# A change to a kernel

A Trainium2 kernel in Tile for eight cores. Each change is traced through the code before it is run; then its result is given, and at the end why.

## The inputs

From the reference program:

~~~python
kernel_name = 'mk_xattn_ffn_d1_seqx_r4_42dba7'
~~~

The reference program's inputs, by name, type and shape, before any split over the cores:

~~~text
x: bfloat16 [4, 512, 512]
ctx_2048: bfloat16 [4, 512, 512]
L0_xattn_q_w: bfloat16 [512, 2048]
L0_xattn_q_b: bfloat16 [2048]
L0_xattn_k_w: bfloat16 [512, 2048]
L0_xattn_k_b: bfloat16 [2048]
L0_xattn_v_w: bfloat16 [512, 2048]
L0_xattn_v_b: bfloat16 [2048]
L0_xattn_ki_w: bfloat16 [512, 2048]
L0_xattn_ki_b: bfloat16 [2048]
L0_xattn_vi_w: bfloat16 [512, 2048]
L0_xattn_vi_b: bfloat16 [2048]
L0_xattn_o_w: bfloat16 [2048, 512]
L0_xattn_o_b: bfloat16 [512]
L0_xattn_nq_s: bfloat16 [2048]
L0_xattn_nkt_s: bfloat16 [2048]
L0_xattn_nki_s: bfloat16 [2048]
L0_ffn_w1: bfloat16 [1408, 512]
L0_ffn_w2: bfloat16 [512, 1408]
L0_ffn_w3: bfloat16 [1408, 512]
~~~

## The kernel

This version passes the check below.

~~~python
import math
from contextlib import ExitStack
import concourse.bass as bass
import concourse.tile as tile
from concourse import mybir
from concourse.libnrt import (
    PhysicalAddress,
    get_dma_mask_from_physical,
    logical_to_physical_core_id,
)
BF = mybir.dt.bfloat16
F32 = mybir.dt.float32
ALU = mybir.AluOpType
ACT = mybir.ActivationFunctionType
AX = mybir.AxisListType
ET = mybir.EngineType
P = 128
NH = 8
MAGIC = 12582912.0
SAFE = 76.0
GROUP = [list(range(8))]
def input_shard_spec():
    pair = ("core_a", "core_b")
    every = ("core_a", "core_b", "hbm")
    spec = {
        "x": (pair, None, None),
        "ctx_2048": (pair, None, None),
        "L0_xattn_o_w": ("hbm", None),
        "L0_ffn_w1": (every, None),
        "L0_ffn_w3": (every, None),
        "L0_ffn_w2": (every, None),
    }
    for n in ("q", "k", "v", "ki", "vi"):
        spec[f"L0_xattn_{n}_w"] = (None, "hbm")
        spec[f"L0_xattn_{n}_b"] = ("hbm",)
    for n in ("nq_s", "nkt_s", "nki_s"):
        spec[f"L0_xattn_{n}"] = ("hbm",)
    return spec
def _target(arm, rank):
    base = arm.logical - arm.logical % 8
    phys = logical_to_physical_core_id(base + rank, arm.node_id_4)
    pa = PhysicalAddress.from_phys(phys, node_id=arm.node_id_4)
    return pa, get_dma_mask_from_physical(int(arm) % 128, phys)
def kernel(tc, ins, outs):
    nc = tc.nc
    with ExitStack() as es:
        _body(tc, nc, ins, outs[0], es)
def _body(tc, nc, ins, out, es):
    x = ins["x"]
    ctx = ins["ctx_2048"]
    W = {n: ins[f"L0_xattn_{n}_w"] for n in ("q", "k", "v", "ki", "vi", "o")}
    w1, w2, w3 = ins["L0_ffn_w1"], ins["L0_ffn_w2"], ins["L0_ffn_w3"]
    hh = nc.sync.partition_id() & 1
    cp = es.enter_context(tc.sbuf_pool(name="const", bufs=1))
    wp = es.enter_context(tc.sbuf_pool(name="work", bufs=2))
    absr = cp.tile([1, 8, 4], F32, name="absr")
    wall = cp.tile([P, 8, 2112], BF, name="wall")
    ssr = cp.tile([P, 8], F32, name="ssr")
    colr = cp.tile([P, 4], F32, name="colr")
    por = [cp.tile([P, 512], F32, name=f"por{i}") for i in range(2)]
    fin = [cp.tile([P, 7, 256], BF, name=f"fin{i}") for i in range(4)]
    es.enter_context(tc.manual_schedule(engines={ET.PE, ET.Activation, ET.DVE, ET.Pool}))
    ones = cp.tile([P, P], BF, name="ones")
    nc.vector.memset(ones[:], 1.0)
    zeros = cp.tile([P, 64], BF, name="zeros")
    nc.vector.memset(zeros[:], 0.0)
    ident = cp.tile([P, P], BF, name="ident")
    nc.gpsimd.memset(ident[:], 0.0)
    nc.gpsimd.affine_select(
        out=ident[:], in_=ident[:], compare_op=ALU.not_equal, fill=1.0,
        base=0, pattern=[[-1, P]], channel_multiplier=1)
    onesf = cp.tile([P, P], F32, name="onesf")
    nc.vector.memset(onesf[:], 1.0)
    epsb = cp.tile([P, 4], F32, name="epsb")
    nc.vector.memset(epsb[:, 0:1], 1e-5)
    nc.vector.memset(epsb[:, 1:2], 2048 * 1e-6)
    nc.vector.memset(epsb[:, 2:3], math.log(2048.0 / math.sqrt(128.0)))
    nc.vector.memset(epsb[:, 3:4], -MAGIC)
    mhalf = cp.tile([P, 1], F32, name="mhalf")
    nc.vector.memset(mhalf[:], -0.5)
    ind = cp.tile([P, 4, 2], BF, name="ind")
    nc.vector.memset(ind[:, 0:2, 0:1], 1.0)
    nc.vector.memset(ind[:, 0:2, 1:2], 0.0)
    nc.vector.memset(ind[:, 2:4, 0:1], 0.0)
    nc.vector.memset(ind[:, 2:4, 1:2], 1.0)
    nc.vector.memset(ind[0:1, 2, 0:1], 1.0)
    nc.vector.memset(ind[0:1, 2, 1:2], 0.0)
    for f in fin[:3]:
        nc.vector.memset(f[:], 0.0)
    nc.scalar.preload_act_table_set("natural_log_exp_and_others")
    vec = cp.tile([64, P], BF, name="vec")
    for i, n in ((2, "ki_b"), (5, "nq_s"), (7, "nki_s"), (1, "k_b"), (6, "nkt_s"),
                 (0, "q_b"), (3, "v_b"), (4, "vi_b")):
        (nc.scalar if i in (2, 5, 7, 1) else nc.gpsimd).dma_start(
            out=vec[8 * i:8 * i + 8, :],
            in_=ins[f"L0_xattn_{n}"].rearrange("(h p) -> h p", p=P))
    cx = cp.tile([P, 4, 512], BF, name="cx", tag="cx")
    for i in range(2):
        nc.sync.dma_start(
            out=cx[:, 2 * i:2 * i + 2, :],
            in_=ctx[0, i * 256:(i + 1) * 256].rearrange("(t p) d -> p t d", p=P))
    wt = {}
    def loadw(n, a, b):
        if n not in wt:
            wt[n] = cp.tile([P, 4, 1024], BF, name=f"w{n}", tag=f"w{n}")
        nc.sync.dma_start(out=wt[n][:, :, a:b], in_=W[n].rearrange("(c p) n -> p c n", p=P)[:, :, a:b])
    xs = cp.tile([P, 4, 512], BF, name="xs")
    for i, off in ((0, hh * 256), (1, 256 - hh * 256)):
        nc.sync.dma_start(
            out=xs[:].rearrange("p (t s) d -> p s t d", s=2)[:, i],
            in_=x[0, bass.ds(off, 256), :].rearrange("(t p) d -> p t d", p=P))
    for a, b in ((0, 256), (256, 512), (512, 1024)):
        loadw("ki", a, b)
        loadw("k", a, b)
    loadw("q", 0, 512)
    loadw("q", 512, 1024)
    n1 = cp.tile([P, 2, 512], BF, name="n1")
    n3 = cp.tile([P, 2, 512], BF, name="n3")
    n2 = cp.tile([64, 1408], BF, name="n2")
    nc.sync.dma_start(out=n1[:, 0, :], in_=w1[0:128, :])
    nc.sync.dma_start(out=n1[0:48, 1, :], in_=w1[128:176, :])
    nc.sync.dma_start(out=n3[:, 0, :], in_=w3[0:128, :])
    nc.sync.dma_start(out=n3[0:48, 1, :], in_=w3[128:176, :])
    nc.sync.dma_start(out=n2[:], in_=w2[:, :])
    for n in ("vi", "v"):
        loadw(n, 0, 512)
        loadw(n, 512, 1024)
    ow = cp.tile([P, NH, 512], BF, name="ow")
    nc.sync.dma_start(out=ow[:], in_=W["o"].rearrange("(h p) n -> p h n", p=P))
    ob = cp.tile([P, 512], BF, name="ob")
    nc.sync.dma_start(out=ob[:], in_=ins["L0_xattn_o_b"][:].partition_broadcast(P))
    kT = cp.tile([P, NH, 512], BF, name="kT", tag="kT")
    qT = cp.tile([P, NH, 512], BF, name="qT")
    aTA = cp.tile([P, NH, 256], BF, name="aTA")
    sso = cp.tile([P, 8], F32, name="sso")
    cT = cp.tile([P, 4, 512], BF, name="cT", tag="cT")
    xT = cp.tile([P, 4, 512], BF, name="xT", tag="xT")
    vA = cp.tile([P, 3, NH, 129], BF, name="vA")
    vM = cp.tile([P, NH, 258], BF, name="vM")
    mean = cp.tile([P, 4], F32, name="mean")
    mean127 = cp.tile([P, 4], F32, name="mean127")
    wr = cp.tile([P, 2112], BF, name="wr")
    wm = cp.tile([P, 2112], BF, name="wm")
    xb = cp.tile([P, 2, 512], F32, name="xb", tag="xn")
    nc.gpsimd.memset(fin[3][:], 0.0)
    nc.gpsimd.memset(vA[:, :, :, 128:129], 1.0)
    nc.gpsimd.memset(vM[:, :, 0:129], 0.0)
    nc.gpsimd.memset(vM[0:1, :, 128:129], 1.0)
    nc.gpsimd.memset(vM[:, :, 257:258], 1.0)
    nc.gpsimd.memset(vM[0:1, :, 257:258], 0.0)
    cc = es.enter_context(tc.collective(
        replica_groups=GROUP,
        shared_outs=[absr[:], wall[:], ssr[:], colr[:]] + [b[:] for b in por + fin],
        sems=10,
    ))
    s_abs, s_w, s_ss, s_col, s_p0, s_p1, *s_fin = cc.sems
    s_po = (s_p0, s_p1)
    def to_pair(buf_out, buf_in, sem):
        for arm in tc.SwitchCoreId([ET.Pool], n=128):
            pa, mask = _target(arm, (arm.logical % 8) ^ 1)
            cc.remote_dma(
                buf_out, buf_in, remote_sem=sem, pid=pa.pnc,
                routing_id=pa.rid, dma_engine_mask=mask,
            )
    def from_pair(buf_out, sem):
        cc.wait_inc(sem, 16, acquire=[buf_out])
    def to_rank0(i, buf_in):
        for arm in tc.SwitchCoreId([ET.Pool], n=128):
            me = arm.logical % 8
            if me:
                pa, mask = _target(arm, 0)
                cc.remote_dma(fin[i][:, me - 1, :], buf_in, remote_sem=s_fin[i], pid=pa.pnc,
                              routing_id=pa.rid, dma_engine_mask=mask)
            else:
                total = sum(
                    bin(get_dma_mask_from_physical(
                        logical_to_physical_core_id(arm.logical + r, arm.node_id_4),
                        int(arm) % 128)).count("1")
                    for r in range(1, 8))
                cc.wait_inc(s_fin[i], total, acquire=[fin[i][:]])
    def stats(src, dst):
        st = wp.tile([P, 6], F32, name="bst")
        nc.vector.bn_stats(st[:], src)
        nc.vector.bn_aggr(dst, st[:])
    with tc.psum_pool(name="ps1", bufs=1, reuse_waits="tile") as pp:
        def bank(name="mm"):
            return pp.tile([P, 512], F32, name=name, tag="mm", bufs=5)
        def tbank(shape, name):
            return pp.tile(shape, BF, name=name, tag="tp", bufs=2)
        def transpose_tokens(src, dst, t, pt, evac=None):
            for c in range(4):
                nc.tensor.transpose(pt[:, c, :], src[:, t, c * P:(c + 1) * P], ident[:])
            evac = evac or (nc.vector.tensor_copy if t % 2 else nc.scalar.copy)
            evac(dst[:, :, t * P:(t + 1) * P], pt[:])
        warm = pp.tile([P, P], F32, name="warm", tag="ss", bufs=1)
        def keep_warm(n):
            for i in range(n):
                nc.tensor.matmul(warm[:], ones[:], ones[:], start=True, stop=True)
        keep_warm(26)
        for t in range(4):
            transpose_tokens(cx, cT, t, pp.tile([P, 4, P], BF, name="ptc", tag="mm", bufs=5))
        keep_warm(14)
        pv = tbank([P, 64], "pv")
        nc.tensor.transpose(pv[:], vec[:], ident[0:64, 0:64])
        vecT = cp.tile([P, 8, 8], F32, name="vecT")
        nc.vector.tensor_copy(vecT[:].rearrange("p a b -> p (a b)"), pv[:])
        QB, KB, KIB = vecT[:, 0], vecT[:, 1], vecT[:, 2]
        vb = cp.tile([P, 8], F32, name="vb")
        bnd = cp.tile([P, 3], BF, name="bnd")
        sk = cp.tile([P, 3, 8], F32, name="sk")
        nc.vector.tensor_mul(sk[:, 0], vecT[:, 5], vecT[:, 7])
        nc.vector.tensor_mul(sk[:, 1], vecT[:, 5], vecT[:, 6])
        nc.vector.tensor_mul(sk[:, 2], sk[:, 1], vecT[:, 1])
        nc.vector.tensor_add(vb[:], vecT[:, 3], vecT[:, 4])
        nc.vector.tensor_reduce(bnd[:, 0:1], sk[:, 0:2].rearrange("p a b -> p (a b)"), AX.X, ALU.max,
                                apply_absolute_value=True)
        xn = cp.tile([P, 4, 512], BF, name="xn", tag="xn")
        mv1 = cp.tile([P, 4, 2], F32, name="mv1")
        rs1 = cp.tile([P, 4], F32, name="rs1")
        sqs = {}
        pss = pp.tile([P, 8, NH], F32, name="pss", tag="ss", bufs=1)
        nc.tensor.matmul(pss[:].rearrange("p t h -> p (t h)"), ones[:], zeros[:], start=True, stop=False, skip_group_check=True)
        def proj_k(h):
            ps = bank()
            hs = slice(h * P, (h + 1) * P)
            for c in range(4):
                nc.tensor.matmul(ps[:, 0:257], wt["ki"][:, c, hs], cT[:, c, 0:257],
                                 start=c == 0, stop=c == 3)
            for c in range(4):
                nc.tensor.matmul(ps[:, 257:512], wt["k"][:, c, hs], cT[:, c, 257:512],
                                 start=c == 0, stop=c == 3)
            sq = wp.tile([P, 512], BF, name="sq", bufs=5)
            nc.scalar.activation(sq[:, 0:257], ps[:, 0:257], ACT.Square, bias=KIB[:, h:h + 1])
            nc.scalar.activation(sq[:, 257:512], ps[:, 257:512], ACT.Square, bias=KB[:, h:h + 1])
            if h < 5:
                nc.scalar.activation(kT[:, h, 257:512], ps[:, 257:512], ACT.Identity,
                                     bias=sk[:, 2, h:h + 1], scale=sk[:, 1, h:h + 1])
            if h == 0:
                for t in range(4):
                    stats(xs[:, t, :], mv1[:, t, :])
            nc.vector.tensor_scalar(kT[:, h, 0:257], ps[:, 0:257], KIB[:, h:h + 1],
                                    sk[:, 0, h:h + 1], ALU.add, ALU.mult)
            if h >= 5:
                nc.vector.tensor_scalar(kT[:, h, 257:512], ps[:, 257:512], KB[:, h:h + 1],
                                        sk[:, 1, h:h + 1], ALU.add, ALU.mult)
            sqs[h] = sq
        def proj_q(h):
            ps = bank()
            hs = slice(h * P, (h + 1) * P)
            for c in range(4):
                nc.tensor.matmul(ps[:], wt["q"][:, c, hs], xT[:, c, :], start=c == 0, stop=c == 3)
            sq = wp.tile([P, 512], BF, name="sq", bufs=5)
            nc.scalar.activation(sq[:], ps[:], ACT.Square, bias=QB[:, h:h + 1])
            nc.vector.tensor_scalar(qT[:, h, :], ps[:], QB[:, h:h + 1], None, ALU.add)
            sqs[h] = sq
        def sumsq(h, o):
            for t in range(4):
                nc.tensor.matmul(pss[:, o + t, h:h + 1], sqs[h][:, t * P:(t + 1) * P], ones[:, 0:1],
                                 start=False, stop=h == NH - 1, skip_group_check=True)
        cen = cp.tile([P, 4, 512], BF, name="cen", tag="cx")
        cmb = cp.tile([P, 4, 3], BF, name="cmb")
        def token_means():
            pm = bank("pm")
            for c in range(4):
                for t in range(4):
                    nc.tensor.matmul(pm[:, 2 * c:2 * c + 2], cx[:, t, c * P:(c + 1) * P], ind[:, t, :],
                                     start=t == 0, stop=t == 3)
            pmv = pm[:, 0:8].rearrange("p (c k) -> p c k", k=2)
            nc.vector.tensor_scalar(cmb[:, :, 0], pmv[:, :, 0], 1.0 / 257, None, ALU.mult)
            nc.vector.tensor_scalar(cmb[:, :, 2], pmv[:, :, 1], 1.0 / 255, None, ALU.mult)
        def centre(c):
            for j, (a, b) in enumerate(((0, 257), (257, 512))):
                nc.vector.tensor_scalar(cen[:, c, a:b], cT[:, c, a:b], cmb[:, c, 2 * j:2 * j + 1],
                                        None, ALU.subtract)
        def weight_transpose(k):
            if k < 2:
                src = (n1, n3)[k]
                pt = tbank([P, 4, 176], "ptw")
                for c in range(4):
                    nc.tensor.transpose(pt[:, c, 0:128], src[:, 0, c * P:(c + 1) * P], ident[:])
                    nc.tensor.transpose(pt[:, c, 128:176], src[0:48, 1, c * P:(c + 1) * P], ident[0:48, 0:48])
            else:
                pt = tbank([P, 11, 64], "ptw2")
                for j in range(11):
                    nc.tensor.transpose(pt[:, j, :], n2[:, j * P:(j + 1) * P], ident[0:64, 0:64])
            nc.scalar.activation(wm[:, k * 704:(k + 1) * 704], pt[:].rearrange("p c f -> p (c f)"),
                                 ACT.Abs, accum_out=ab[:, k:k + 1])
            nc.vector.tensor_copy(wr[:, k * 704:(k + 1) * 704], pt[:].rearrange("p c f -> p (c f)"))
        ab = cp.tile([P, 4], F32, name="ab")
        abo = cp.tile([1, 4], F32, name="abo")
        nc.vector.memset(ab[:], 0.0)
        LAG = 3
        for h in range(NH):
            proj_k(h)
            if h >= LAG:
                sumsq(h - LAG, 0)
            if h == 1:
                token_means()
            if h == 1:
                nc.scalar.activation(rs1[:], mv1[:, :, 1], ACT.Ln, bias=epsb[:, 0:1])
                nc.scalar.activation(rs1[:], rs1[:], ACT.Exp, scale=-0.5)
                for t, eng in ((0, nc.vector), (2, nc.gpsimd), (1, nc.vector), (3, nc.gpsimd)):
                    eng.tensor_scalar(
                        xn[:, t, :], xs[:, t, :], mv1[:, t, 0:1], rs1[:, t:t + 1], ALU.subtract, ALU.mult)
            if h >= 4:
                transpose_tokens(xn, xT, h - 4, tbank([P, 4, P], "pt"))
        thr = cp.tile([P, 4], F32, name="thr")
        nthr = cp.tile([P, 4], F32, name="nthr")
        def share_mean():
            pab = bank("pab")
            nc.tensor.matmul(pab[:, 0:4], onesf[:], ab[:], start=True, stop=True)
            nc.vector.tensor_copy(abo[:], pab[0:1, 0:4])
            inc = cc.remote_dma_broadcast_einops(absr[:], abo[:], remote_sem=s_abs, repeat="R p f -> S p R f")
            cc.wait_inc(s_abs, inc, acquire=[absr[:]])
        def thresholds():
            pam = bank("pam")
            nc.tensor.matmul(pam[:, 0:32], onesf[0:1, :], absr[:].rearrange("p r f -> p (r f)"),
                             start=True, stop=True)
            nc.vector.tensor_reduce(mean[:], pam[:, 0:32].rearrange("p (r f) -> p f r", f=4), AX.X, ALU.add)
            nc.vector.tensor_scalar(mean[:], mean[:], 1.0 / (1408 * 512), 1e-5, ALU.mult, ALU.max)
            nc.vector.tensor_scalar(thr[:], mean[:], 0.5 * (1 + 2.0 ** -20), None, ALU.mult)
            nc.vector.tensor_scalar(nthr[:], mean[:], -0.5 * (1 + 2.0 ** -20), None, ALU.mult)
            nc.vector.tensor_scalar(mean127[:], mean[:], 0.5 / 127.0, None, ALU.mult)
        def ternary(k):
            ks = slice(k * 704, (k + 1) * 704)
            nc.scalar.activation(wm[:, ks], wr[:, ks], ACT.Sign, bias=nthr[:, k:k + 1])
            nc.scalar.activation(wr[:, ks], wr[:, ks], ACT.Sign, bias=thr[:, k:k + 1])
            nc.gpsimd.tensor_tensor(wm[:, ks], wm[:, ks], wr[:, ks], ALU.add)
        for h in range(NH):
            proj_q(h)
            if h == 0:
                for k in range(NH - LAG, NH):
                    sumsq(k, 0)
            if h >= LAG:
                sumsq(h - LAG, 4)
            if h in (1, 2, 3):
                weight_transpose(h - 1)
            if h == 6:
                share_mean()
            if 1 <= h < 5:
                centre(h - 1)
            if h == 5:
                nc.vector.tensor_copy(cmb[:, :, 1:2], cen[:, :, 256:257])
                nc.vector.memset(cen[:, :, 256:257], 0.0)
        pc = bank("pc")
        def const_values(n, a, b):
            o = 0 if n == "vi" else 16
            w = b - a
            for h in range(NH):
                hs = slice(h * P, (h + 1) * P)
                for c in range(4):
                    nc.tensor.matmul(pc[:, o + w * h:o + w * h + w], wt[n][:, c, hs], cmb[:, c, a:b],
                                     start=c == 0, stop=c == 3)
        def proj_v(t):
            n = "vi" if t < 2 else "v"
            dst = (vA[:, 0, :, 0:128], vA[:, 1, :, 0:128], vM[:, :, 129:257], vA[:, 2, :, 0:128])[t]
            for hf in range(2):
                ps = bank()
                for c in range(4):
                    nc.tensor.matmul(ps[:], cen[:, c, t * P:(t + 1) * P],
                                     wt[n][:, c, hf * 512:(hf + 1) * 512], start=c == 0, stop=c == 3)
                src = ps[:].rearrange("p (b d) -> p b d", d=P)
                (nc.scalar.copy if hf else nc.vector.tensor_copy)(dst[:, hf * 4:hf * 4 + 4], src)
        sumsq(NH - 3, 4)
        sumsq(NH - 2, 4)
        const_values("vi", 0, 2)
        sumsq(NH - 1, 4)
        own_ss = cp.tile([P, 8], F32, name="own_ss")
        hmax = cp.tile([P, 8], F32, name="hmax")
        nc.vector.tensor_reduce(own_ss[:], pss[:], AX.X, ALU.add)
        nc.vector.tensor_copy(sso[:, 0:4], own_ss[:, 0:4])
        nc.vector.tensor_copy(sso[:, 4:8:2], own_ss[:, 5:8:2])
        nc.vector.tensor_copy(sso[:, 5:8:2], own_ss[:, 4:8:2])
        to_pair(ssr[:], sso[:], s_ss)
        nc.vector.tensor_reduce(hmax[:], pss[:], AX.X, ALU.max)
        from_pair(ssr[:], s_ss)
        pcv = pc[:, 0:16].rearrange("p (h k) -> p h k", k=2)
        cv = cp.tile([P, 8], F32, name="cv")
        v256 = cp.tile([P, 8], BF, name="v256")
        nc.vector.tensor_copy(v256[:], pcv[:, :, 1])
        proj_v(0)
        for i in range(2):
            p8 = bank("p8")
            for h in range(4):
                nc.tensor.matmul(p8[0:1, h * P:(h + 1) * P], v256[:, 4 * i + h:4 * i + h + 1], ident[:],
                                 start=True, stop=True)
            nc.scalar.copy(vM[0:1, 4 * i:4 * i + 4, 0:128],
                           p8[0:1, :].rearrange("p (h d) -> p h d", d=P))
        const_values("v", 2, 3)
        rt = cp.tile([P, 8], F32, name="rt")
        rb = cp.tile([P, 2, 512], BF, name="rb")
        dg = cp.tile([P, 8, P], BF, name="dg")
        nc.vector.tensor_add(rt[:], ssr[:], own_ss[:])
        nc.scalar.activation(rt[:], rt[:], ACT.Ln, bias=epsb[:, 1:2])
        nc.scalar.activation(rt[:], rt[:], ACT.Exp, scale=-0.5)
        for t in range(8):
            nc.vector.tensor_scalar(dg[:, t, :], ident[:], rt[:, t:t + 1], None, ALU.mult)
        proj_v(1)
        thresholds()
        for i in range(2):
            pb = bank("pb")
            for t in range(4):
                nc.tensor.matmul(pb[:, t * P:(t + 1) * P], ones[:], dg[:, 4 * i + t, :], start=True, stop=True)
            nc.scalar.copy(rb[:, i, :], pb[:])
        def scale_qk(eng, h):
            eng.tensor_tensor(kT[:, h, :], kT[:, h, :], rb[:, 0, :], ALU.mult)
            eng.tensor_tensor(qT[:, h, :], qT[:, h, :], rb[:, 1, :], ALU.mult)
        for h in range(6, NH):
            scale_qk(nc.gpsimd, h)
        scale_qk(nc.vector, 0)
        ternary(0)
        proj_v(2)
        scale_qk(nc.vector, 1)
        ternary(1)
        proj_v(3)
        ternary(2)
        scale_qk(nc.vector, 2)
        nc.vector.tensor_add(cv[:], vb[:], pcv[:, :, 0])
        nc.vector.tensor_add(cv[:], cv[:], pc[:, 16:24])
        chl = cp.tile([P, 8, 2], BF, name="chl")
        nc.vector.tensor_copy(chl[:, :, 0], cv[:])
        nc.vector.tensor_sub(chl[:, :, 1], cv[:], chl[:, :, 0])
        for h in range(3, 6):
            scale_qk(nc.vector, h)
        nc.vector.tensor_mul(hmax[:], hmax[:], rt[:])
        nc.vector.tensor_mul(hmax[:], hmax[:], rt[:])
        nc.vector.tensor_reduce(bnd[:, 1:3], hmax[:].rearrange("p (a b) -> p a b", a=2), AX.X, ALU.max)
    escale = 2048.0 / math.sqrt(128.0)
    aTB = cp.tile([P, NH, 512], BF, name="aTB", tag="wvi")
    rec = cp.tile([P, NH, 4, 2], F32, name="rec")
    x2 = cp.tile([P, 2, 512], F32, name="x2", tag="cx")
    poo = cp.tile([P, 2, 512], F32, name="poo", tag="wki")
    xcs = cp.tile([P, 2, 512], F32, name="xcs", tag="xT")
    xqs = cp.tile([P, 2, 2, 512], BF, name="xqs", tag="cT")
    am = cp.tile([P, 2], F32, name="am")
    st4 = cp.tile([P, 2, 4], F32, name="st4")
    sqj = cp.tile([P, 512], BF, name="sqj")
    mx = cp.tile([P, 2], F32, name="mx")
    qsc = cp.tile([P, 2], F32, name="qsc")
    sc = cp.tile([P, 2, 2], F32, name="sc")
    def flip(pt, u, evac=nc.scalar.copy):
        h, half = u % NH, u // NH
        for qc in range(2):
            nc.tensor.transpose(pt[:, qc, :], ohs[u][:, qc, :], ident[:])
        dst = aTB[:, h, bass.ds(guard[0], 256)] if half else aTA[:, h, :]
        evac(dst, pt[:, 0:2].rearrange("p t q -> p (t q)"))
    def oproj(ps, s, heads=range(NH)):
        aT = (aTA, aTB)[s // 2]
        for h in heads:
            nc.tensor.matmul(ps, aT[:, h, (s % 2) * P:(s % 2 + 1) * P], ow[:, h, :],
                             start=h == 0, stop=h == NH - 1)
    def send_partial(t, ps):
        nc.scalar.copy(poo[:, t, :], ps)
        to_pair(por[t][:], poo[:, t, :], s_po[t])
        from_pair(por[t][:], s_po[t])
    def chain0():
        xt, xc = x2[:, 0, :], xcs[:, 0, :]
        mv, rs = st4[:, 0, 0:2], st4[:, 0, 3:4]
        a, q = am[:, 0:1], qsc[:, 0:1]
        nc.gpsimd.tensor_tensor(xt, xt, por[0][:], ALU.add)
        yield
        stats(xt, mv)
        nc.gpsimd.tensor_scalar(rs, mv[:, 1:2], 1e-5, None, ALU.add)
        nc.gpsimd.tensor_tensor(rs, rs, mhalf[:], ALU.pow)
        yield
        nc.vector.tensor_scalar(xc, xt, mv[:, 0:1], None, ALU.subtract)
        nc.vector.tensor_reduce(mx[:, 0:1], xc, AX.X, ALU.max, apply_absolute_value=True)
        nc.vector.tensor_scalar(a, mx[:, 0:1], rs, 1e-5, ALU.mult, ALU.max)
        nc.vector.reciprocal(q, a)
        nc.vector.tensor_scalar(q, q, rs, 127.0, ALU.mult, ALU.mult)
        nc.vector.tensor_scalar(xc, xc, q, MAGIC, ALU.mult, ALU.add)
        nc.vector.tensor_scalar(xqs[:, 0, 0, :], xc, MAGIC, None, ALU.subtract)
        nc.vector.tensor_scalar(sc[:, 0, :], mean127[:, 0:2], a, None, ALU.mult)
        yield
    def chain(t):
        xt, xc = x2[:, t, :], xcs[:, t, :]
        sm, nm, ssx, rs = (st4[:, t, i:i + 1] for i in range(4))
        a, q = am[:, t:t + 1], qsc[:, t:t + 1]
        nc.vector.scalar_tensor_tensor(xt, xt, 0.0, por[t][:], ALU.add, ALU.add, accum_out=sm)
        yield
        nc.vector.tensor_scalar(nm, sm, -1.0 / 512, None, ALU.mult)
        nc.vector.tensor_scalar(xc, xt, nm, None, ALU.add)
        nc.scalar.activation(sqj[:], xt, ACT.Square, bias=nm, accum_out=ssx)
        nc.gpsimd.tensor_scalar(rs, ssx, 1.0 / 512, 1e-5, ALU.mult, ALU.add)
        nc.gpsimd.tensor_tensor(rs, rs, mhalf[:], ALU.pow)
        nc.vector.tensor_reduce(mx[:, t:t + 1], xc, AX.X, ALU.max, apply_absolute_value=True)
        yield
        nc.vector.tensor_scalar(a, mx[:, t:t + 1], rs, 1e-5, ALU.mult, ALU.max)
        nc.vector.reciprocal(q, a)
        nc.vector.tensor_scalar(q, q, rs, 127.0, ALU.mult, ALU.mult)
        nc.vector.tensor_scalar(xc, xc, q, MAGIC, ALU.mult, ALU.add)
        nc.vector.tensor_scalar(xqs[:, 0, t, :], xc, MAGIC, None, ALU.subtract)
        nc.vector.tensor_scalar(sc[:, t, :], mean127[:, 0:2], a, None, ALU.mult)
        yield
    PTs, ohs, late, guard = {}, {}, [], []
    def finish_values():
        if late:
            o, v, r, a = late.pop()
            nc.vector.scalar_tensor_tensor(o, v, r, a, ALU.mult, ALU.add)
    NU = 2 * NH
    with tc.psum_pool(name="ps2", bufs=1, reuse_waits="tile") as pp:
        def scores(u):
            h, half = u % NH, u // NH
            PTs[u] = wp.tile([P, 4, 256], BF, name="PT", bufs=3)
            s2 = pp.tile([P, 4, 256], F32, name="s2", tag="s", bufs=2)
            for kc in range(4):
                nc.tensor.matmul(s2[:, kc, :], kT[:, h, kc * P:(kc + 1) * P],
                                 qT[:, h, half * 256:half * 256 + 256], start=True, stop=True)
            nc.scalar.activation(PTs[u][:], s2[:], ACT.Exp, scale=escale)
        def values(u, qc):
            h, half = u % NH, u // NH
            if qc == 0:
                ohs[u] = wp.tile([P, 2, P], BF, name="oh", bufs=4)
            PT = PTs[u]
            qs = slice(qc * P, (qc + 1) * P)
            av = pp.tile([P, 512], F32, name="av", tag="av", bufs=3)
            mm = lambda o, k, v, **kw: nc.tensor.matmul(o, PT[:, k, qs], v, skip_group_check=True, **kw)
            mm(av[:, 0:258], 2, vM[:, h, :], start=True, stop=False)
            mm(av[:, 0:129], 0, vA[:, 0, h, :], start=False, stop=False)
            mm(av[:, 0:129], 1, vA[:, 1, h, :], start=False, stop=False)
            mm(av[:, 129:258], 3, vA[:, 2, h, :], start=False, stop=True)
            avv = av[:, 0:258].rearrange("p (a b) -> p a b", a=2)
            r = rec[:, h, 2 * half + qc, :]
            nc.vector.reciprocal(r, avv[:, :, 128])
            finish_values()
            tmp = wp.tile([P, P], F32, name="tmp", bufs=3)
            nc.vector.tensor_scalar(tmp[:], avv[:, 0, 0:128], r[:, 0:1], None, ALU.mult)
            late.append((ohs[u][:, qc, :], avv[:, 1, 0:128], r[:, 1:2], tmp[:]))
        def small(name):
            return pp.tile([P, 512], F32, name=name, tag="av", bufs=3)
        col = cp.tile([P, 4], F32, name="col")
        hl = cp.tile([P, 2, 4], BF, name="hl")
        def const_col():
            pr = small("pr")
            for j in range(4):
                for h in range(NH):
                    nc.tensor.matmul(pr[:, 2 * j:2 * j + 2], ow[:, h, j * P:(j + 1) * P], chl[:, h, :],
                                     start=h == 0, stop=h == NH - 1)
            prs = cp.tile([P, 8], F32, name="prs")
            nc.vector.tensor_copy(prs[:], pr[:, 0:8])
            prv = prs[:].rearrange("p (j k) -> p j k", k=2)
            nc.vector.tensor_add(col[:], prv[:, :, 0], prv[:, :, 1])
            to_pair(colr[:], col[:], s_col)
            from_pair(colr[:], s_col)
            return cc.remote_dma_broadcast_einops(wall[:], wm[:], remote_sem=s_w, repeat="R p f -> S p R f")
        def const_row():
            pr2 = small("pr2")
            for j in range(4):
                for k in range(2):
                    nc.tensor.matmul(pr2[:, j * P:(j + 1) * P], hl[:, k, j:j + 1].to_broadcast([P, P]),
                                     ident[:], start=k == 0, stop=k == 1)
            crow = cp.tile([P, 512], F32, name="crow")
            nc.scalar.copy(crow[:], pr2[:])
            nc.gpsimd.tensor_tensor(crow[:], crow[:], ob[:], ALU.add)
            for t in range(2):
                nc.gpsimd.tensor_tensor(xb[:, t, :], xs[:, 2 * t, :], crow[:], ALU.add)
        def const_split():
            nc.vector.tensor_add(col[:], col[:], colr[:])
            nc.vector.tensor_copy(hl[:, 0, :], col[:])
            nc.vector.tensor_sub(hl[:, 1, :], col[:], hl[:, 0, :])
        bm = cp.tile([1, 4], F32, name="bm")
        spare = cp.tile([1, 1], mybir.dt.int32, name="spare")
        def bound_rows():
            pb = small("pbnd")
            for i in range(3):
                nc.tensor.matmul(pb[0:1, i * P:(i + 1) * P], bnd[:, i:i + 1], ident[:], start=True, stop=True)
            nc.vector.tensor_reduce(bm[:, 0:3], pb[0:1, 0:3 * P].rearrange("p (a b) -> p a b", a=3),
                                    AX.X, ALU.max)
            nc.vector.tensor_mul(bm[:, 3:4], bm[:, 0:1], bm[:, 0:1])
            nc.vector.scalar_tensor_tensor(bm[:, 3:4], bm[:, 3:4], bm[:, 1:2], bm[:, 2:3], ALU.mult, ALU.mult)
            nc.vector.tensor_scalar(bm[:, 3:4], bm[:, 3:4], (SAFE / escale) ** 2, -256.0, ALU.is_lt, ALU.mult)
            nc.vector.tensor_scalar(spare[:], bm[:, 3:4], 256.0, None, ALU.add)
        def guarded():
            qm = cp.tile([P, 2], F32, name="qm")
            qr = cp.tile([P, 2], F32, name="qr")
            qp = cp.tile([P, 512], BF, name="qp", tag="n1")
            qt = cp.tile([P, 4, P], BF, name="qt", tag="n3")
            qo = cp.tile([P, P], F32, name="qo")
            qb = cp.tile([P, P], BF, name="qb")
            def head(h):
                for qc in range(4):
                    q0 = qc * P
                    s1 = pp.tile([P, 512], F32, name="s1", tag="av", bufs=3)
                    nc.tensor.matmul(s1[:], qT[:, h, q0:q0 + P], kT[:, h, :], start=True, stop=True)
                    for i, (a, b) in enumerate(((0, 257), (257, 512))):
                        nc.vector.tensor_reduce(qm[:, i:i + 1], s1[:, a:b], AX.X, ALU.max)
                    nc.vector.tensor_scalar(qm[:], qm[:], -escale, None, ALU.mult)
                    for i, (a, b) in enumerate(((0, 257), (257, 512))):
                        nc.scalar.activation(qp[:, a:b], s1[:, a:b], ACT.Exp, scale=escale, bias=qm[:, i:i + 1])
                    pt = pp.tile([P, 4, P], BF, name="ptg", tag="tp", bufs=1)
                    for kc in range(4):
                        nc.tensor.transpose(pt[:, kc, :], qp[:, kc * P:(kc + 1) * P], ident[:])
                    nc.scalar.copy(qt[:], pt[:])
                    av = pp.tile([P, 512], F32, name="avg", tag="av", bufs=3)
                    mm = lambda o, k, v, **kw: nc.tensor.matmul(o, qt[:, k, :], v, skip_group_check=True, **kw)
                    mm(av[:, 0:258], 2, vM[:, h, :], start=True, stop=False)
                    mm(av[:, 0:129], 0, vA[:, 0, h, :], start=False, stop=False)
                    mm(av[:, 0:129], 1, vA[:, 1, h, :], start=False, stop=False)
                    mm(av[:, 129:258], 3, vA[:, 2, h, :], start=False, stop=True)
                    avv = av[:, 0:258].rearrange("p (a b) -> p a b", a=2)
                    nc.vector.reciprocal(qr[:], avv[:, :, 128])
                    nc.vector.tensor_scalar(qo[:], avv[:, 0, 0:128], qr[:, 0:1], None, ALU.mult)
                    nc.vector.scalar_tensor_tensor(qb[:], avv[:, 1, 0:128], qr[:, 1:2], qo[:], ALU.mult, ALU.add)
                    pf = pp.tile([P, 4, P], BF, name="ptf", tag="tp", bufs=1)
                    nc.tensor.transpose(pf[:, 0, :], qb[:], ident[:])
                    aT = (aTA, aTB)[qc // 2]
                    nc.scalar.copy(aT[:, h, (qc % 2) * P:(qc % 2 + 1) * P], pf[:, 0, :])
            with tc.If(guard[0] != 0):
                with tc.For_i(0, NH, 1) as i:
                    head(i)
        scores(0)
        ch0 = chain0()
        for u in range(NU):
            if u == NH + 2:
                finish_values()
                guarded()
            if u + 1 < NU:
                scores(u + 1)
            if u + 2 == NU:
                nc.scalar.preload_act_table_set("silu_and_others")
            values(u, 0)
            if u > 1:
                pt = pp.tile([P, 2, P], BF, name="pt", tag="tp", bufs=1)
                flip(pt, u - 2, nc.vector.tensor_copy if u == NU - 1 else nc.scalar.copy)
            values(u, 1)
            if u == 2:
                bound_rows()
            if u == 5:
                guard.append(nc.values_load(
                    spare[:], min_val=0, max_val=256,
                    skip_runtime_bounds_check_because="a comparison gives 0 or 1, so this is 0 or 256"))
            if u == 1:
                inc_w = const_col()
            if u == 5:
                const_split()
            if u == 6:
                const_row()
                cc.wait_inc(s_w, inc_w, acquire=[wall[:]])
            if u == NH + 2:
                pA = small("pA")
                oproj(pA[:], 1)
                send_partial(0, pA[:])
            if u == NH + 3:
                pB = small("pB")
                oproj(pB[:], 0)
                nc.vector.tensor_add(x2[:, 0, :], xb[:, 0, :], pB[:])
            if u in (12, 14):
                next(ch0)
        finish_values()
    with tc.psum_pool(name="ps3", bufs=1, reuse_waits="tile") as pp:
        def bank(name="mm"):
            return pp.tile([P, 512], F32, name=name, tag="mm", bufs=6)
        def tbank(shape, name):
            return pp.tile(shape, BF, name=name, tag="tp", bufs=2)
        yos = cp.tile([P, 2, 512], BF, name="yos", tag="kT")
        xqTs = {}
        def transpose_in(t):
            pt = tbank([P, 4, P], "pt")
            for c in range(4):
                nc.tensor.transpose(pt[:, c, :], xqs[:, 0, t, c * P:(c + 1) * P], ident[:])
            xqT = xqs[:, 1, t, :].rearrange("p (c q) -> p c q", q=P)
            nc.scalar.copy(xqT, pt[:])
            xqTs[t] = xqT
        hus, hms, hqs, gs = {}, {}, {}, {}
        def up_mm(t, nb):
            rr = slice(2 * nb, 2 * nb + 2)
            g1, g3 = bank("g1"), bank("g3")
            for g, o in ((g1, 0), (g3, 704)):
                for c in range(4):
                    nc.tensor.matmul(g[:, 0:352], xqTs[t][:, c, :],
                                     wall[:, rr, o + c * 176:o + (c + 1) * 176],
                                     start=c == 0, stop=c == 3)
            if nb == 0:
                hus[t] = cp.tile([P, 1408], F32, name="hu", tag=("wv", "wk")[t])
                hms[t] = wp.tile([P, 4], F32, name="hm")
            gs[t, nb] = g1, g3
        def up_silu(t, nb):
            g1, g3 = gs[t, nb]
            sl = wp.tile([P, 352], F32, name="sl", bufs=3)
            nc.scalar.activation(sl[:], g1[:, 0:352], ACT.Silu, scale=sc[:, t, 0:1])
            gs[t, nb] = sl, g3
        def up_mul(t, nb):
            sl, g3 = gs[t, nb]
            nc.vector.tensor_mul(hus[t][:, nb * 352:(nb + 1) * 352], sl[:], g3[:, 0:352])
        def up_max(t, nb):
            hslice = hus[t][:, nb * 352:(nb + 1) * 352]
            nc.vector.tensor_reduce(hms[t][:, nb:nb + 1], hslice, AX.X, ALU.max, apply_absolute_value=True)
        cos = {}
        def chain_mid(t):
            hu = hus[t]
            ha = wp.tile([P, 1], F32, name="ha")
            hs = wp.tile([P, 1], F32, name="hs")
            co = wp.tile([P, 1], F32, name="co")
            nc.vector.tensor_reduce(ha[:], hms[t][:], AX.X, ALU.max)
            nc.vector.tensor_scalar(ha[:], ha[:], sc[:, t, 1:2], 1e-5, ALU.mult, ALU.max)
            nc.vector.reciprocal(hs[:], ha[:])
            nc.vector.tensor_scalar(hs[:], hs[:], sc[:, t, 1:2], 127.0, ALU.mult, ALU.mult)
            if not t:
                hqs[2] = cp.tile([P, 2, 1408], BF, name="hq", tag="wq")
            hq = hqs[2][:, t]
            for i, (a, b) in enumerate(((0, 512), (512, 1024), (1024, 1408))):
                nc.vector.tensor_scalar(hu[:, a:b], hu[:, a:b], hs[:], MAGIC, ALU.mult, ALU.add)
                if t and i != 1:
                    nc.vector.tensor_scalar(hq[:, a:b], hu[:, a:b], MAGIC, None, ALU.subtract)
                elif t:
                    nc.scalar.activation(hq[:, a:b], hu[:, a:b], ACT.Identity, bias=epsb[:, 3:4])
            nc.vector.tensor_mul(co[:], ha[:], mean127[:, 2:3])
            cos[t] = co
            hqs[t] = hq
        def late_round(a, b):
            nc.scalar.activation(hqs[0][:, a:b], hus[0][:, a:b], ACT.Identity, bias=epsb[:, 3:4])
        hqTs = cp.tile([P, 2, 11, P], BF, name="hqTs")
        def transpose_mid(t):
            for a, b in ((0, 4), (4, 8), (8, 11)):
                pt = tbank([P, 4, P], "pth")
                for j in range(a, b):
                    nc.tensor.transpose(pt[:, j - a, :], hqs[t][:, j * P:(j + 1) * P], ident[:])
                nc.scalar.copy(hqTs[:, t, a:b, :], pt[:, 0:b - a, :])
        outv = out[:].flatten_outer_dims().rearrange("(r t p) d -> t p r d", t=2, p=P)
        def down(t, i, a, b):
            py = bank("py")
            for j in range(11):
                nc.tensor.matmul(
                    py[:, 0:b - a], hqTs[:, t, j, :],
                    wall[:, a // 64:b // 64, 1408 + j * 64:1408 + (j + 1) * 64],
                    start=j == 0, stop=j == 10)
            yo = yos[:, t, a:b]
            nc.vector.scalar_tensor_tensor(yo, py[:, 0:b - a], cos[t][:], x2[:, t, a:b], ALU.mult, ALU.add)
            to_rank0(i, yo)
            stores.append((t, i, a, b))
        stores = []
        flip(tbank([P, 4, P], "pt"), NU - 2, nc.vector.tensor_copy)
        pC = bank("pC")
        oproj(pC[:], 3, range(4))
        flip(tbank([P, 4, P], "pt"), NU - 1, nc.vector.tensor_copy)
        next(ch0)
        oproj(pC[:], 3, range(4, NH))
        send_partial(1, pC[:])
        pD = bank("pD")
        oproj(pD[:], 2)
        transpose_in(0)
        nc.vector.tensor_add(x2[:, 1, :], xb[:, 1, :], pD[:])
        ch1 = chain(1)
        next(ch1)
        up_mm(0, 0)
        up_silu(0, 0)
        next(ch1)
        up_mul(0, 0)
        up_mm(0, 1)
        up_silu(0, 1)
        next(ch1)
        up_mul(0, 1)
        up_max(0, 0)
        up_mm(0, 2)
        up_silu(0, 2)
        up_mul(0, 2)
        up_max(0, 1)
        transpose_in(1)
        up_mm(0, 3)
        up_silu(0, 3)
        up_mul(0, 3)
        up_max(0, 2)
        up_max(0, 3)
        chain_mid(0)
        for nb in range(4):
            up_mm(1, nb)
            up_silu(1, nb)
            if nb < 3:
                late_round((0, 512, 1024)[nb], (512, 1024, 1408)[nb])
            up_mul(1, nb)
            if nb:
                up_max(1, nb - 1)
        up_max(1, 3)
        transpose_mid(0)
        chain_mid(1)
        down(0, 0, 0, 256)
        down(0, 1, 256, 512)
        transpose_mid(1)
        down(1, 2, 0, 256)
        down(1, 3, 256, 512)
        for arm in tc.SwitchCoreId([ET.SP], n=128):
            if arm.logical % 8 == 0:
                for t, i, a, b in stores:
                    nc.sync.dma_start(out=outv[t, :, 0, a:b], in_=yos[:, t, a:b])
                    nc.sync.dma_start(out=outv[t, :, 1:8, a:b], in_=fin[i][:])
~~~

## The check

Each version is built for the chip and then run in the instruction-level simulator with its race detector on. The run must end, and the outputs must be finite and agree with the reference within bounds. A version can fail by a data race, a semaphore race, a deadlock, NaN or inf, wrong values, a read of memory that it has not written, or a refusal by the build. The simulator fills memory that was never written with NaN and refuses most reads of bytes that still belong to an earlier tile. Tile gives a tile its slot at its first write; tiles of one tag take their slots in the order in which the code first writes them, while other ready work may be reordered; a deadlock over slots is found when the kernel is built. The race detector takes semaphore waits and drains, with what follows from them, as order. Queue order serves between TensorE's matmuls and transposes, except in the row-tile case below; on another engine it does not order a compute instruction's write after an earlier compute instruction's read, whatever the distance. It also counts as data races, when nothing orders them, two engines on one PSUM bank and 32-partition quadrant, reads included; two matmuls from different row tiles of one tiling mode into one bank and quadrant; and two Pool instructions in which different Q7 cores both read or both write the same 16 partitions, the cores being counted from each operand's start partition. A wait on an engine's compute instruction covers its earlier compute instructions. Most reads of SBUF or PSUM bytes last written under another tensor's name are refused, padding included.

## Change 1, to the kernel above

~~~diff
--- before.py
+++ after.py
@@ -335,13 +335,16 @@
                 sumsq(h - LAG, 4)
             if h in (1, 2, 3):
                 weight_transpose(h - 1)
-            if h == 6:
+            if h == 4:
                 share_mean()
             if 1 <= h < 5:
                 centre(h - 1)
             if h == 5:
                 nc.vector.tensor_copy(cmb[:, :, 1:2], cen[:, :, 256:257])
                 nc.vector.memset(cen[:, :, 256:257], 0.0)
+        def scale_qk(eng, h):
+            eng.tensor_tensor(kT[:, h, :], kT[:, h, :], rb[:, 0, :], ALU.mult)
+            eng.tensor_tensor(qT[:, h, :], qT[:, h, :], rb[:, 1, :], ALU.mult)
         pc = bank("pc")
         def const_values(n, a, b):
             o = 0 if n == "vi" else 16
@@ -351,7 +354,7 @@
                 for c in range(4):
                     nc.tensor.matmul(pc[:, o + w * h:o + w * h + w], wt[n][:, c, hs], cmb[:, c, a:b],
                                      start=c == 0, stop=c == 3)
-        def proj_v(t):
+        def proj_v(t, bank):
             n = "vi" if t < 2 else "v"
             dst = (vA[:, 0, :, 0:128], vA[:, 1, :, 0:128], vM[:, :, 129:257], vA[:, 2, :, 0:128])[t]
             for hf in range(2):
@@ -378,7 +381,14 @@
         cv = cp.tile([P, 8], F32, name="cv")
         v256 = cp.tile([P, 8], BF, name="v256")
         nc.vector.tensor_copy(v256[:], pcv[:, :, 1])
-        proj_v(0)
+        thresholds()
+        ternary(0)
+        proj_v(0, bank)
+        rt = cp.tile([P, 8], F32, name="rt")
+        rtb = cp.tile([P, 8], BF, name="rtb")
+        nc.vector.tensor_add(rt[:], ssr[:], own_ss[:])
+        nc.scalar.activation(rt[:], rt[:], ACT.Ln, bias=epsb[:, 1:2])
+        nc.scalar.activation(rtb[:], rt[:], ACT.Exp, scale=-0.5)
         for i in range(2):
             p8 = bank("p8")
             for h in range(4):
@@ -386,45 +396,15 @@
                                  start=True, stop=True)
             nc.scalar.copy(vM[0:1, 4 * i:4 * i + 4, 0:128],
                            p8[0:1, :].rearrange("p (h d) -> p h d", d=P))
-        const_values("v", 2, 3)
-        rt = cp.tile([P, 8], F32, name="rt")
         rb = cp.tile([P, 2, 512], BF, name="rb")
-        dg = cp.tile([P, 8, P], BF, name="dg")
-        nc.vector.tensor_add(rt[:], ssr[:], own_ss[:])
-        nc.scalar.activation(rt[:], rt[:], ACT.Ln, bias=epsb[:, 1:2])
-        nc.scalar.activation(rt[:], rt[:], ACT.Exp, scale=-0.5)
-        for t in range(8):
-            nc.vector.tensor_scalar(dg[:, t, :], ident[:], rt[:, t:t + 1], None, ALU.mult)
-        proj_v(1)
-        thresholds()
         for i in range(2):
             pb = bank("pb")
             for t in range(4):
-                nc.tensor.matmul(pb[:, t * P:(t + 1) * P], ones[:], dg[:, 4 * i + t, :], start=True, stop=True)
-            nc.scalar.copy(rb[:, i, :], pb[:])
-        def scale_qk(eng, h):
-            eng.tensor_tensor(kT[:, h, :], kT[:, h, :], rb[:, 0, :], ALU.mult)
-            eng.tensor_tensor(qT[:, h, :], qT[:, h, :], rb[:, 1, :], ALU.mult)
-        for h in range(6, NH):
-            scale_qk(nc.gpsimd, h)
-        scale_qk(nc.vector, 0)
-        ternary(0)
-        proj_v(2)
-        scale_qk(nc.vector, 1)
+                nc.tensor.matmul(pb[:, t * P:(t + 1) * P], rtb[:, 4 * i + t:4 * i + t + 1].to_broadcast([P, P]),
+                                 ident[:], start=True, stop=True)
+            (nc.vector.tensor_copy if i else nc.scalar.copy)(rb[:, i, :], pb[:])
+        const_values("v", 2, 3)
         ternary(1)
-        proj_v(3)
-        ternary(2)
-        scale_qk(nc.vector, 2)
-        nc.vector.tensor_add(cv[:], vb[:], pcv[:, :, 0])
-        nc.vector.tensor_add(cv[:], cv[:], pc[:, 16:24])
-        chl = cp.tile([P, 8, 2], BF, name="chl")
-        nc.vector.tensor_copy(chl[:, :, 0], cv[:])
-        nc.vector.tensor_sub(chl[:, :, 1], cv[:], chl[:, :, 0])
-        for h in range(3, 6):
-            scale_qk(nc.vector, h)
-        nc.vector.tensor_mul(hmax[:], hmax[:], rt[:])
-        nc.vector.tensor_mul(hmax[:], hmax[:], rt[:])
-        nc.vector.tensor_reduce(bnd[:, 1:3], hmax[:].rearrange("p (a b) -> p a b", a=2), AX.X, ALU.max)
     escale = 2048.0 / math.sqrt(128.0)
     aTB = cp.tile([P, NH, 512], BF, name="aTB", tag="wvi")
     rec = cp.tile([P, NH, 4, 2], F32, name="rec")
@@ -492,11 +472,15 @@
         nc.vector.tensor_scalar(xqs[:, 0, t, :], xc, MAGIC, None, ALU.subtract)
         nc.vector.tensor_scalar(sc[:, t, :], mean127[:, 0:2], a, None, ALU.mult)
         yield
-    PTs, ohs, late, guard = {}, {}, [], []
+    PTs, ohs, tmps, late, guard = {}, {}, {}, [], []
     def finish_values():
         if late:
-            o, v, r, a = late.pop()
-            nc.vector.scalar_tensor_tensor(o, v, r, a, ALU.mult, ALU.add)
+            u, qc, avv, r = late.pop()
+            nc.vector.tensor_tensor(tmps[u][:, qc], avv[:, :, 0:128],
+                                    r.rearrange("p (a o) -> p a o", o=1).to_broadcast([P, 2, P]), ALU.mult)
+            if qc:
+                (nc.vector if u == NU - 1 else nc.gpsimd).tensor_tensor(
+                    ohs[u][:], tmps[u][:, :, 0], tmps[u][:, :, 1], ALU.add)
     NU = 2 * NH
     with tc.psum_pool(name="ps2", bufs=1, reuse_waits="tile") as pp:
         def scores(u):
@@ -511,6 +495,7 @@
             h, half = u % NH, u // NH
             if qc == 0:
                 ohs[u] = wp.tile([P, 2, P], BF, name="oh", bufs=4)
+                tmps[u] = wp.tile([P, 2, 2, P], F32, name="tmp", bufs=2)
             PT = PTs[u]
             qs = slice(qc * P, (qc + 1) * P)
             av = pp.tile([P, 512], F32, name="av", tag="av", bufs=3)
@@ -523,9 +508,7 @@
             r = rec[:, h, 2 * half + qc, :]
             nc.vector.reciprocal(r, avv[:, :, 128])
             finish_values()
-            tmp = wp.tile([P, P], F32, name="tmp", bufs=3)
-            nc.vector.tensor_scalar(tmp[:], avv[:, 0, 0:128], r[:, 0:1], None, ALU.mult)
-            late.append((ohs[u][:, qc, :], avv[:, 1, 0:128], r[:, 1:2], tmp[:]))
+            late.append((u, qc, avv, r))
         def small(name):
             return pp.tile([P, 512], F32, name=name, tag="av", bufs=3)
         col = cp.tile([P, 4], F32, name="col")
@@ -541,8 +524,6 @@
             prv = prs[:].rearrange("p (j k) -> p j k", k=2)
             nc.vector.tensor_add(col[:], prv[:, :, 0], prv[:, :, 1])
             to_pair(colr[:], col[:], s_col)
-            from_pair(colr[:], s_col)
-            return cc.remote_dma_broadcast_einops(wall[:], wm[:], remote_sem=s_w, repeat="R p f -> S p R f")
         def const_row():
             pr2 = small("pr2")
             for j in range(4):
@@ -608,43 +589,70 @@
             with tc.If(guard[0] != 0):
                 with tc.For_i(0, NH, 1) as i:
                     head(i)
+        def vbank():
+            return small("pv")
+        scale_qk(nc.vector, 0)
+        proj_v(1, vbank)
         scores(0)
+        scale_qk(nc.vector, 1)
+        ternary(2)
+        scale_qk(nc.gpsimd, 6)
+        inc_w = cc.remote_dma_broadcast_einops(wall[:], wm[:], remote_sem=s_w, repeat="R p f -> S p R f")
+        scale_qk(nc.gpsimd, 7)
+        proj_v(2, vbank)
+        scores(1)
+        scale_qk(nc.vector, 2)
+        proj_v(3, vbank)
+        for h in range(3, 6):
+            scale_qk(nc.vector, h)
+        nc.vector.tensor_add(cv[:], vb[:], pcv[:, :, 0])
+        nc.vector.tensor_add(cv[:], cv[:], pc[:, 16:24])
+        chl = cp.tile([P, 8, 2], BF, name="chl")
+        nc.vector.tensor_copy(chl[:, :, 0], cv[:])
+        nc.vector.tensor_sub(chl[:, :, 1], cv[:], chl[:, :, 0])
+        nc.vector.tensor_mul(hmax[:], hmax[:], rtb[:])
+        nc.vector.tensor_mul(hmax[:], hmax[:], rtb[:])
+        nc.vector.tensor_reduce(bnd[:, 1:3], hmax[:].rearrange("p (a b) -> p a b", a=2), AX.X, ALU.max)
         ch0 = chain0()
         for u in range(NU):
             if u == NH + 2:
                 finish_values()
                 guarded()
-            if u + 1 < NU:
+            if 1 <= u and u + 1 < NU:
                 scores(u + 1)
             if u + 2 == NU:
                 nc.scalar.preload_act_table_set("silu_and_others")
             values(u, 0)
             if u > 1:
                 pt = pp.tile([P, 2, P], BF, name="pt", tag="tp", bufs=1)
-                flip(pt, u - 2, nc.vector.tensor_copy if u == NU - 1 else nc.scalar.copy)
+                flip(pt, u - 2, nc.scalar.copy if u % 2 else nc.vector.tensor_copy)
             values(u, 1)
             if u == 2:
                 bound_rows()
+            if u == 4:
+                const_col()
             if u == 5:
                 guard.append(nc.values_load(
                     spare[:], min_val=0, max_val=256,
                     skip_runtime_bounds_check_because="a comparison gives 0 or 1, so this is 0 or 256"))
-            if u == 1:
-                inc_w = const_col()
-            if u == 5:
+            if u == 7:
+                cc.wait_inc(s_w, inc_w, acquire=[wall[:]])
+                from_pair(colr[:], s_col)
                 const_split()
-            if u == 6:
+            if u == 8:
                 const_row()
-                cc.wait_inc(s_w, inc_w, acquire=[wall[:]])
             if u == NH + 2:
                 pA = small("pA")
                 oproj(pA[:], 1)
-                send_partial(0, pA[:])
+                nc.scalar.copy(poo[:, 0, :], pA[:])
             if u == NH + 3:
+                to_pair(por[0][:], poo[:, 0, :], s_po[0])
                 pB = small("pB")
                 oproj(pB[:], 0)
                 nc.vector.tensor_add(x2[:, 0, :], xb[:, 0, :], pB[:])
-            if u in (12, 14):
+            if u == NH + 5:
+                from_pair(por[0][:], s_po[0])
+            if u in (13, 14):
                 next(ch0)
         finish_values()
     with tc.psum_pool(name="ps3", bufs=1, reuse_waits="tile") as pp:
~~~

### Trace

1. Hunks in order.
 - `share_mean()` moves from h == 6 to h == 4. It touches ab, abo, absr, s_abs and one `mm` bank.
 - `scale_qk` is defined earlier.
 - `proj_v` takes a `bank` argument.
 - `thresholds()` and `ternary(0)` move ahead of `proj_v(0, bank)`. rtb (BF [P,8]) replaces dg.
 - rb comes from a broadcast rtb column times ident.
 - The end of ps1 loses `proj_v(1..3)`, most `scale_qk`, `ternary(2)`, the cv/chl lines and the hmax lines.
 - `finish_values` becomes a broadcast multiply into tmps plus an add, mostly on Pool. tmp becomes [P,2,2,P] F32 with 2 bufs.
 - `const_col` loses its wait and the wall broadcast.
 - The removed work reappears in ps2, with `vbank` on tag `av`.
 - Loop positions move: const_col to u = 4, the s_w and s_col waits to 7, const_row to 8, the por[0] send to 11 and its wait to 13, chain0 to 13 and 14. `flip` alternates engines.

2. Is ab complete at h == 4? `weight_transpose(h - 1)` runs at h = 1, 2, 3, so columns 0 to 2 are accumulated, and column 3 comes from `nc.vector.memset(ab[:], 0.0)`. The Pool wait on s_abs follows the same core's send. Closed.

3. `thresholds()` needs absr, which `cc.wait_inc(s_abs, inc, acquire=[absr[:]])` acquires. `ternary(0)` needs thr, nthr and wr[0:704], all written earlier. Closed.

4. Is the rtb matmul right? The stationary operand is [P,P] with every column equal to rtb[:, j], and the moving operand is ident. Then out[m, n] = sum over k of rtb[k]·ident[k, n] = rtb[n], the value that ones times diag gave. The old dg was rounded to bf16 too. The operand is SBUF bf16 with step 0 in the free dimension, inside the column-step range that the Trainium skill gives for fast weight load on its TensorE page. hmax times rtb mixes F32 and BF elementwise, and VectorE computes in fp32. Closed.

5. `finish_values`: avv[:, :, 0:128] is [P,2,128] in PSUM and r broadcasts to [P,2,128] in SBUF, so there is one PSUM input. The output tmps[u][:, qc] is [P,2,128]. At qc = 1 the add reads tmps[u][:, :, 0] and tmps[u][:, :, 1], both [P,2,128] in SBUF, so Pool touches no PSUM.
 - u = 0: values(0,0) only appends. values(0,1) multiplies qc 0. values(1,0) multiplies qc 1 and adds into ohs[0]. flip(0) comes at u = 2, after that.
 - u = 9: the pending qc 1 is drained by `finish_values()` before `guarded()`.
 - u = 15: the last item is drained after the loop, and `u == NU - 1` selects vector.
 - tmps[u+2] is first written in values(u+2,1), after the add of u was issued in values(u+1,0). Two slots suffice.
 - At most two av tiles are live with one pending, so three slots serve. Closed.

6. SBUF growth: tmp goes from 3·512 to 2·2048 bytes, +2560. dg frees 2048 and rtb adds little. Small.

7. Scores order: before the loop come scores(0) and scores(1), and u = 1 issues scores(2) under `if 1 <= u and u + 1 < NU`. PT with 3 slots holds 0, 1 and 2. Each head's scale_qk precedes its scores (0 and 1 directly; 2 to 7 before the loop). Closed.

8. Semaphores. The wall broadcast on Pool follows `ternary(2)`. Its wait at u = 7 follows the send in every core's own written order. s_col is sent at 4 and awaited at 7, before const_split. s_p0 is sent at 11 and awaited at 13, before the first `next(ch0)` in that same trip. Every send precedes the Pool waits that could block it. ch0 is still advanced three times in all. Closed.

9. Shared tags. cen (`cx`) is now read in ps2 by proj_v(1..3), and x2 with that tag is first written at u = 11. wt["vi"] is read by proj_v(1), and aTB is first written at u = 10. wt["v"] and hu lie further apart. Slots are given at first write, so the early tile() calls do no harm. A DVE `flip` with `bass.ds(guard[0], 256)` is first needed at u = 10, after values_load at 5. Closed.

10. pc is the remaining moved read. `pc = bank("pc")` is a `mm` tile of ps1, filled by `const_values("vi", 0, 2)` and `const_values("v", 2, 3)`. Its reads `nc.vector.tensor_add(cv[:], vb[:], pcv[:, :, 0])` and `pc[:, 16:24]` now stand inside `with tc.psum_pool(name="ps2", ...)`, after ps1's block has ended. Do ps2's tiles need pc's bank? ps1 counts mm 5 + tp 2 + ss 1 = 8 banks. ps2 counts s 2·2 (4 KiB per partition each), av 3 and tp 1 = 8 banks. PSUM has 8 banks per partition by the Trainium skill's PSUM page, so some ps2 slot must be pc's bank.

11. What precedes the cv adds? DVE runs in written order under `manual_schedule`: scale_qk 0, the hf 0 copy of proj_v(1), scale_qk 1, that of proj_v(2), scale_qk 2, that of proj_v(3), scale_qk 3 to 5, then the cv adds. PE runs proj_v(1), scores(0), proj_v(2), scores(1), proj_v(3). Both s slots and at least two av slots are first written before proj_v(3).
 - If pc's bank lies in an s slot, scores(0) or scores(1) waits for pc's release. The release waits for the cv add, the cv add stands behind the DVE copy of proj_v(3), and that copy waits for PE behind scores. This is a cycle.
 - If the bank lies in av, the cycle exists when proj_v is given that slot. Two other slots could carry it.
 - If it lies in tp, first written by flip at u = 2, there is no cycle.
 The bank layout is not printed, so the slot is not fixed by the code.

12. If closing ps1 instead ends pc's life at once, seven of the eight banks may be rewritten by av and s tiles before the cv adds, and the read meets another tile's bytes. Release after all accessors makes the cycle of step 11 the more natural result.

13. Weighing: arithmetic, semaphores, scores and SBUF slots all close. The one open fault is pc used past its pool. Four of eight banks give a sure cycle, and three more a possible one. The forecast is a slot deadlock found at build. A stale PSUM read ranks second, and a lucky bank that passes is third.

Verdict before the run: it deadlocks (chance of passing: 29 in 100).

### Result

The version deadlocked.

~~~text
concourse.bass_interp.DeadlockException: Deadlock detected!
Core 0, ins I-913, BassTilePoolBoundary (release boundary of pool ps1) from kernel.py::185 deadlocked waiting for instruction I-1003, InstTensorTensor from kernel.py::608 to complete in instruction I-913
Core 0, ins I-913, BassTilePoolBoundary (release boundary of pool ps1) from kernel.py::185 deadlocked waiting for instruction I-1004, InstTensorTensor from kernel.py::609 to complete in instruction I-913
Core 0, ins I-913, BassTilePoolBoundary (release boundary of pool ps1) from kernel.py::185 deadlocked waiting for instruction I-3094, BassTileRelease from test.py::544 to start in instruction I-913
Core 0, ins I-926, BassTilePoolBoundary (alloc boundary of pool ps2) from kernel.py::485 deadlocked waiting for instruction I-913, BassTilePoolBoundary (release boundary of pool ps1) from kernel.py::185 to start in instruction I-926
Core 0, ins I-936, InstMatmult from kernel.py::363 deadlocked waiting for instruction I-926, BassTilePoolBoundary (alloc boundary of pool ps2) from kernel.py::485 to complete in instruction I-936
Core 0, ins I-937, InstMatmult from kernel.py::363 deadlocked waiting for instruction I-926, BassTilePoolBoundary (alloc boundary of pool ps2) from kernel.py::485 to complete in instruction I-937
Core 0, ins I-937, InstMatmult from kernel.py::363 deadlocked waiting for instruction I-936, InstMatmult from kernel.py::363 to start in instruction I-937
Core 0, ins I-938, InstMatmult from kernel.py::363 deadlocked
~~~

## Trying a fix

Steps 10 and 11 found it, though pool boundaries, not one bank, close the cycle: I-913 (ps1 release) waits for the likely `cv` adds I-1003 and I-1004; I-926 (ps2 alloc) waits for I-913, and matmul I-936 for I-926. The print is cut. Both `pc` reads belong inside ps1.

~~~diff
--- before.py
+++ after.py
@@ -405,4 +405,6 @@
             (nc.vector.tensor_copy if i else nc.scalar.copy)(rb[:, i, :], pb[:])
         const_values("v", 2, 3)
+        nc.vector.tensor_add(cv[:], vb[:], pcv[:, :, 0])
+        nc.vector.tensor_add(cv[:], cv[:], pc[:, 16:24])
         ternary(1)
     escale = 2048.0 / math.sqrt(128.0)
@@ -606,6 +608,4 @@
         for h in range(3, 6):
             scale_qk(nc.vector, h)
-        nc.vector.tensor_add(cv[:], vb[:], pcv[:, :, 0])
-        nc.vector.tensor_add(cv[:], cv[:], pc[:, 16:24])
         chl = cp.tile([P, 8, 2], BF, name="chl")
         nc.vector.tensor_copy(chl[:, :, 0], cv[:])
~~~

Both adds now follow the last matmuls into `pc` and precede every ps2 instruction, so ps1 can end. No other ps1 tile is read later: `hmax` and `own_ss` are in SBUF. No tile or byte is added, and `cv` keeps its values for `chl`. The remaining risk is a fault in the moved projections, the Pool adds or the split exchanges that the deadlock hid. Chance of passing: 83 in 100.

The patched version passed the check.

By the patch's line numbers, lines 608 and 609 of the failing version, which the message names, are the two `cv` adds. The run confirms that the two adds were the fault and that the deadlock hid no second fault that the check finds; the patched version was not run on a chip. The patch cures the fault. It gives up only the late place of both adds: they now hold DVE until `const_values("v", 2, 3)` is done, before `scale_qk(nc.vector, 0)`. The rest of the change stays.

## Why change 1 failed

By the message, the opening of ps2 waits for all of ps1 to be released, and that release waits for every last use of a ps1 tile. An instruction that uses a ps1 tile must therefore not stand, in its engine's written order, behind one that needs a ps2 tile, nor wait for the result of one. In the first kernel both adds stood inside the ps1 block, so nothing ahead of them needed ps2.

On a chip. The build stops while the instructions are being ordered, so no program exists and nothing reaches a chip.

The trace in hindsight. Steps 10 and 11 decided it: `pc` is read past its pool's block, and the adds stand behind the `proj_v(3)` copy on DVE. False is step 11's "If it lies in tp, first written by flip at u = 2, there is no cycle": ps2 is allocated as a whole and waits for all of ps1, so any bank deadlocks. The same step's "Two other slots could carry it", said of av, falls with it. Step 13's "Four of eight banks give a sure cycle, and three more a possible one" is also false: all eight do, and no lucky bank passes. Step 12's "the read meets another tile's bytes" is ruled out, since the release waits for the adds. Step 8's "Every send precedes the Pool waits that could block it" misdescribes `cc.wait_inc`, which by default executes nothing and itself holds no engine; this core's later accesses of the acquired buffer wait. Step 2's "The Pool wait on s_abs" makes the same mistake. Step 1's "most `scale_qk`" is false too: all eight calls leave ps1, and only the definition stays there. The patched version leaves the semaphore, scores and `finish_values` changes of steps 5, 7 and 8 intact.

To carry over. When work moves from one `psum_pool` block into the next, check every tile of the first pool for reads or writes left in the second, and whether those stand behind, or wait for, instructions that need the second pool's tiles.
